# A change to a kernel

A Trainium2 kernel in raw Bass. Each change is traced through the code before it is run; then its result is given, and at the end why.

## The inputs

From the reference program:

~~~python
kernel_name = 'mk_conv_attn_hybrid_d2_conv_nchw256_r4_57004c'
~~~

The reference program's inputs, by name, type and shape:

~~~text
x: float32 [8, 64, 56, 56]
L0_conv_weight: float32 [64, 576]
L1_attn_Wq: float32 [64, 64]
L1_attn_bq: float32 [64]
L1_attn_Wk: float32 [64, 64]
L1_attn_bk: float32 [64]
L1_attn_Wv: float32 [64, 64]
L1_attn_bv: float32 [64]
L1_ffn_gate_w: float32 [64, 16]
L1_ffn_gate_b: float32 [16]
L1_ffn_w1: float32 [16, 64, 128]
L1_ffn_w2: float32 [16, 64, 128]
L1_ffn_w3: float32 [16, 128, 64]
~~~

## The kernel

This version passes the check below. Parts that the changes do not touch are left out, as marked.

~~~python
import concourse.bass as bass
from concourse import mybir
from contextlib import ExitStack
f32 = mybir.dt.float32
f32r = mybir.dt.float32r
i32 = mybir.dt.int32
u32 = mybir.dt.uint32
ALU = mybir.AluOpType
ACT = mybir.ActivationFunctionType
AX = mybir.AxisListType
BATCHES, CHANNELS, SIDE = 8, 64, 56
TOKENS = SIDE * SIDE
ROWS = 8
CHUNK = ROWS * SIDE
CHUNKS = TOKENS // CHUNK
ALL = BATCHES * CHUNKS
TILE = 112
PER = CHUNK // TILE
TILES = TOKENS // TILE
PAD = SIDE + 2
TAPS = 9
EXPERTS, HIDDEN, TOP = 16, 128, 2
SLOTS = 128
SORTED_MOST = TOP * TOKENS // SLOTS + EXPERTS - 1
SLICE = -(-SORTED_MOST // CHUNKS)
PAIRS = SLICE // 2
# ... lines 27 to 30 left out
FX_PARTS = ((0, 3), (3, PAIRS))
OCOLS = CHANNELS + 1
GN_EPS, LN_EPS = 1e-5, 1e-5
ONE = 1
# ... lines 35 to 46 stand in the diff
EXPERT_STEPS_ALONE = sorted(
    (at + 4 * g, order, name, g) for g in range(PAIRS) for at, order, name in
# ... lines 49 to 55 stand in the diff
class Link:
    def __init__(self, engine, sem, start):
        self.engine, self.sem, self.start, self.count = engine, sem, start, 0
    def __call__(self, instruction, apart=False):
# ... lines 60 to 62 left out
class At:
    def __init__(self, u, c):
        self.u, self.c, self.static = u, c, isinstance(c, int)
        self.n = CHUNKS * u + c
        self.attends = 0 <= u < BATCHES
        self.ahead = self.attends and not (u == BATCHES - 1 and self.static and c == CHUNKS - 1)
        self.next_u = u + 1 if self.static and c == CHUNKS - 1 else u
        self.next_c = 0 if self.static and c == CHUNKS - 1 else c + 1
    def index(self, stage):
        first = CHUNKS * self.u - LAG[stage] + (self.c if self.static else 1)
        last = first if self.static else first + CHUNKS - 3
        if last < 0:
            return 0
        if first >= ALL:
            return ALL
        return CHUNKS * self.u - LAG[stage] + self.c
    def active(self, stage):
        if stage == "held":
            return self.attends
        if stage == "stats":
            return 0 <= self.u + 2 < BATCHES
        first = CHUNKS * self.u - LAG[stage] + (self.c if self.static else 1)
        return 0 <= first < ALL
    def batch(self, stage):
        return (CHUNKS * self.u - LAG[stage] + (self.c if self.static else 1)) // CHUNKS
    def pair_count(self):
        return LAST_PAIRS if self.static and self.chunk("experts") == CHUNKS - 1 else PAIRS
    def pairs_before(self):
        index = self.index("experts")
        if isinstance(index, int):
            return index // CHUNKS * ALL_PAIRS + index % CHUNKS * PAIRS
        return self.batch("experts") * ALL_PAIRS + self.chunk("experts") * PAIRS
    def chunk(self, stage):
        return self.index(stage) - CHUNKS * self.batch(stage)
# ... lines 97 to 105 left out
def build(nc, x, conv_w, wq, bq, wk, bk, wv, bv, gate_w, gate_b, w1, w2, w3, out):
# ... lines 107 to 114 left out
    with ctx:
        def sb(name, shape, dt=f32):
            return ctx.enter_context(nc.sbuf_tensor(name, shape, dt))
        def pb(name, shape, dt=f32):
            return ctx.enter_context(nc.psum_tensor(name, shape, dt))
        ident = sb("ident", [128, 128])
        pair_mean = sb("pair_mean", [128, 128])
        before = sb("before", [TILE, TILE])
# ... lines 123 to 127 left out
        tile_f = sb("tile_f", [TILE, SORTED_TILES])
        not_first = sb("not_first", [TILE, EXPERTS * TILES])
        raw_w = sb("raw_w", [128, TAPS * CHANNELS])
        raw_a = sb("raw_a", [CHANNELS, 3, CHANNELS])
# ... lines 132 to 141 stand in the diff
        gate_s = sb("gate_s", [128, EXPERTS])
        gate_bb = sb("gate_bb", [TILE, EXPERTS])
        x_st = sb("x_st", [128, CHUNK])
        gn_stats = sb("gn_stats", [128, CHUNKS, 6])
        gn_mv = sb("gn_mv", [128, 2])
        gn_mean, gn_d, gn_q, gn_e, gn_var, gn_rstd, gn_bias = [
            sb(f"gn_{n}", [128, 1]) for n in ("mean", "d", "q", "e", "var", "rstd", "bias")]
# ... lines 149 to 152 left out
        x_conv = sb("x_conv", [128, CHUNK])
        tok = sb("tok", [TILE, TILES, CHANNELS])
        tok_held = sb("tok_held", [TILE, PER, CHANNELS])
        ln_s = sb("ln_s", [TILE, 4, PER])
        ln2_s = sb("ln2_s", [TILE, 4, PER])
        ln_c = sb("ln_c", [TILE, PER, CHANNELS])
        ln2_c = sb("ln2_c", [TILE, PER, CHANNELS])
# ... lines 160 to 172 stand in the diff
        xn2_now = sb("xn2_now", [TILE, PER, 128])
        xn2T = sb("xn2T", [128, CHUNK])
        logit = sb("logit", [TILE, PER, EXPERTS])
# ... lines 176 to 180 left out
        gates = sb("gates", [TILE, 4, 2, TILES])
# ... lines 182 to 208 left out
        first_st = sb("first_st", [128, 2 * CHUNK])
        spare = (first_st[:], w3s[:].rearrange("p e c -> p (e c)"),
                 fx[:].rearrange("p t a c -> p (t a c)"))
        first_image = [at[:, half * CHUNK:(half + 1) * CHUNK] for at in spare for half in range(2)] + [x_st[:]]
# ... lines 213 to 216 left out
        out_s = sb("out_s", [CHANNELS, CHUNK])
        ps_s = [pb(f"ps_s{i}", [128, 512]) for i in range(2)]
        ps_m = [pb(f"ps_m{i}", [128, 512]) for i in range(2)]
        ps_o = pb("ps_o", [128, 512])
        ps_x = pb("ps_x", [128, 512])
        ps_y = pb("ps_y", [128, 512])
        ps_z = pb("ps_z", [128, 512])
        started = ctx.enter_context(nc.semaphore("started"))
        names = """weights_in w12_in w_twice wt_done wt_ready w_link aug_link aug_ready qk_prod_done qk_hi_ready qk_ready consts pool_chain
# ... lines 226 to 229 left out
            qa_ready max_done max_red maxneg_ready shiftT_done shift_ready s_done p_ready pv_done
            z_ready outp_done o_link o_used t_out_dma
            ln2_link r_var r_rstd r_xn_ready r_t_done r_t_ready logit_done r_link gates_link logit_used gate_d_ready gate_e_ready
            gate_ready picks_ready total_done total_ready rank_done rank_ready rt_link slots_ready experts_ready
            slot_to_ready row_ready held scattered fx_a_in fx_b_in fx_t_done fx_hi_ready fx_lo_ready h_done th_ready f_link hid_ready ht_done
# ... lines 235 to 238 left out
        def cols(c):
            return bass.ds(c * CHUNK, CHUNK)
# ... lines 241 to 249 left out
        def _(sp):
            sp.wait_ge(started, 1)
            for half in range(2):
                for c in range(CHUNKS):
                    sp.dma_start(first_image[c][64 * half:64 * half + 64, :], x_v[0, :, c * CHUNK:(c + 1) * CHUNK])\
                        .then_inc(s["image_in"], 16)
            for half in range(2):
# ... lines 257 to 263 stand in the diff
            sp.dma_start(gate_s[0:CHANNELS, :], gate_w).then_inc(s["weights_in"], 16)
            def load_halo(b, c, first, rows, count):
                wait_apart(sp, s["xconv_ready"], ONE + count)
                for half in range(2):
                    sp.dma_start(xh[64 * half:64 * half + 64, rows, :].rearrange("p h w -> p (h w)"),
                                 x_v[b, :, bass.ds(first * SIDE, (rows.stop - rows.start) * SIDE)])\
                        .then_inc(s["xh_in"], 16)
            def load_slice(at, part):
                nxt = At(at.next_u, at.next_c) if at.static else None
                active, b, c, count = (at.active("experts"), at.batch("experts"), at.chunk("experts") + 1, PAIRS) \
                    if nxt is None else \
                    (nxt.active("experts"), nxt.batch("experts"), nxt.chunk("experts"), nxt.pair_count())
                first, last = FX_PARTS[part]
                if active and first < count:
                    if part == 0:
                        wait_apart(sp, s["scattered"], ZEROS + (b + 1) * (16 * TOP * TILES))
                    if at.active("experts"):
                        wait_apart(sp, s["fx_t_done"], ONE + at.pairs_before() + min(last, at.pair_count()))
                    last = min(last, count)
                    for twice in range(2):
                        sp.dma_start(fx[:, 2 * first:2 * last, twice, :],
                                     sorted_x[b % 2][bass.ds((c * SLICE + 2 * first) * SLOTS, 2 * (last - first) * SLOTS)]
                                     .rearrange("(t p) c -> p t c", p=SLOTS)).then_inc((s["fx_a_in"], s["fx_b_in"])[part], 16)
            def store_out(at):
                k = at.index("combine")
                wait_apart(sp, s["out_ready"], ONE + k + 1)
                sp.dma_start(out_v[at.batch("combine"), :, cols(at.chunk("combine"))], out_s[:]).then_inc(s["stored"], 16)
            def body(at, following=None):
                if at.active("stats") and at.u > -2:
                    n = at.n + 2 * CHUNKS
                    wait_apart(sp, s["stats_done"], ONE + n)
                    for half in range(2):
                        sp.dma_start(x_st[64 * half:64 * half + 64, :], x_v[at.u + 2, :, cols(at.c)])\
                            .then_inc(s["x_st_in"], 16)
                if at.active("combine"):
                    k = at.index("combine")
# ... lines 300 to 318 left out
                if at.active("pre") and following is not None:
                    b, c, rows = following
# ... lines 321 to 327 left out
                if at.active("experts"):
                    many = 2 * at.pair_count()
                    wait_apart(sp, s["fy_ready"], ONE + at.pairs_before() + at.pair_count())
                    if at.batch("experts") >= 2:
                        wait_apart(sp, s["gathered"], ZEROS + (at.batch("experts") - 1) * (16 * TOP * TILES))
# ... lines 333 to 348 left out
        def _(pool):
# ... lines 350 to 355 left out
            chain = Link(pool, s["pool_chain"], 0)
            chain(g.memset(ident[:], 0.0))
            chain(g.affine_select(out=ident[:], in_=ident[:], compare_op=ALU.not_equal, fill=1.0, base=0,
                                  pattern=[[-1, 128]], channel_multiplier=1))
            chain(g.memset(pair_mean[:], 0.5))
            pm = pair_mean[:].rearrange("p (j k) -> p j k", k=2)
            chain(g.affine_select(out=pm, in_=pm, compare_op=ALU.is_ge, fill=0.0, base=0,
                                  pattern=[[-2, 64], [0, 2]], channel_multiplier=1))
            chain(g.affine_select(out=pm, in_=pm, compare_op=ALU.is_ge, fill=0.0, base=1,
                                  pattern=[[2, 64], [0, 2]], channel_multiplier=-1))
            chain(g.memset(ones[:], 1.0))
            chain(g.affine_select(out=before[:], in_=ones[:], compare_op=ALU.is_gt, fill=0.0, base=0,
                                  pattern=[[1, TILE]], channel_multiplier=-1))
            chain(g.memset(minus_half[:], -0.5))
            for first, last in FX_PARTS:
                for j in range(2 * (last - first)):
                    chain(g.memset(digit[:, 2 * first + j:2 * first + j + 1], float(EXPERTS ** j)))
            chain(g.iota(expert_i[:], pattern=[[1, EXPERTS]], base=0, channel_multiplier=0))
            chain(g.iota(tile_i[:], pattern=[[SLOTS, SORTED_TILES]], base=0, channel_multiplier=0))
            chain(g.tensor_copy(expert_f[:], expert_i[:]))
            chain(g.tensor_copy(tile_f[:], tile_i[:]))
            chain(g.memset(not_first[:], 1.0))
            chain(g.memset(not_first[:].rearrange("p (e t) -> p e t", t=TILES)[:, :, 0:1], 0.0))
            for part in (xg_hi, xg_lo):
# ... lines 380 to 391 stand in the diff
            chain(g.memset(fy[:], 0.0))
            g.memset(gn_q[:], 0.0).then_inc(s["consts"], 1)
            for p in range(2):
# ... lines 395 to 400 left out
            def scatter(at):
                m, b = at.index("scatter"), at.batch("scatter")
# ... lines 403 to 407 left out
                g.tensor_copy(slot_to[:], slot[:, b % 4, :, tiles(at.chunk("scatter"))]).then_inc(s["slot_to_ready"], 1)
# ... lines 409 to 415 left out
            def gather(at):
                k, b = at.index("combine"), at.batch("combine")
                wait_apart(pool, s["fy_out"], ONE + (b + 1) * CHUNKS * 16)
                wait_apart(pool, s["c_ready"], ONE + k)
                g.tensor_copy(slot_of[:], slot[:, b % 4, :, tiles(at.chunk("combine"))]).then_inc(s["slot_of_ready"], 1)
# ... lines 421 to 426 left out
            def norm1(at):
                wait_apart(pool, s["ln_var"], ONE + at.index("pre") + 1)
                g.tensor_tensor(ln_s[:, 3, :], ln_s[:, 2, :], minus_half[0:TILE, :], ALU.pow).then_inc(s["ln_rstd"], 1)
            def norm2(at):
                wait_apart(pool, s["r_var"], ONE + at.index("post") + 1)
# ... lines 432 to 441 left out
        def _(act):
            a = nc.scalar
            act.wait_ge(started, 1)
            def normed(at):
                n, rows = at.index("pre"), halo(at)
                act.wait_ge(s["gn_scale_ready"], ONE + at.batch("pre") + 1)
# ... lines 448 to 451 left out
            def hold(at):
                wait_apart(act, s["o_used"], ONE + at.n)
                a.activation(tok_held[:], tok[:, tiles(at.c), :], ACT.Copy).then_inc(s["held"], 1)
            def tokens(at):
                n = at.index("pre")
                if at.attends:
                    act.wait_ge(s["held"], ONE + at.n + 1)
# ... lines 459 to 462 left out
            def turned(at):
                n = at.index("pre")
                act.wait_ge(s["xt_done"], ONE + n + 1)
                a.activation(k_a[at.batch("pre") % 2][:, cols(at.c)], ps_y[:, 0:CHUNK], ACT.Copy).then_inc(s["k_ready"], 1)
            def turned2(at):
# ... lines 468 to 470 left out
                a.activation(xn2T[:], ps_y[:, 0:CHUNK], ACT.Copy).then_inc(s["r_t_ready"], 1)
            def gate_exp(at):
# ... lines 473 to 475 left out
                a.activation(gate_e[:], gate_d[:], ACT.Exp).then_inc(s["gate_e_ready"], 1)
            def combined(at):
                k = at.index("combine")
                act.wait_ge(s["c_t_done"], ONE + k + 1)
                act.wait_ge(s["stored"], ONE + k * 16)
                a.activation(out_s[:], ps_y[0:CHANNELS, 0:CHUNK], ACT.Copy).then_inc(s["out_ready"], 1)
            def expert(at, name, pair):
                f = at.pairs_before() + pair
                if name == "fx":
                    act.wait_ge(s["fx_t_done"], ONE + f + 1)
                    act.wait_ge(s["h_done"], ONE + f)
                    a.activation(fx_hi[:], ps_z[:, 0:2 * SLOTS], ACT.Copy).then_inc(s["fx_hi_ready"], 1)
                elif name == "hidden":
                    act.wait_ge(s["h_done"], ONE + f + 1)
                    act.wait_ge(s["hid_ready"], ONE + f)
                    a.activation(th[:], ps_x[:].rearrange("p (t m h) -> p t m h", t=2, m=2)[:, :, 0, :],
                                 ACT.Tanh, scale=0.5).then_inc(s["th_ready"], 1)
                elif name == "turn":
                    act.wait_ge(s["ht_done"], ONE + f + 1)
                    act.wait_ge(s["y_done"], ONE + f)
                    a.activation(hidT[:], (ps_z if at.attends else ps_m[0])[:, 0:2 * SLOTS], ACT.Copy).then_inc(s["ht_ready"], 1)
                elif name == "down":
# ... lines 498 to 500 left out
                    a.activation(fy[:, 2 * pair:2 * pair + 2, :],
                                 (ps_x if at.attends else ps_m[1])[:, 0:2 * CHANNELS].rearrange("p (t c) -> p t c", c=CHANNELS),
                                 ACT.Copy, scale=0.5).then_inc(s["fy_ready"], 1)
            events = {"normed": normed, "hold": hold, "tokens": tokens, "turned": turned,
                      "turned2": turned2, "gate_exp": gate_exp, "combined": combined}
            def next_queries(n):
                act.wait_ge(s["q_done"], ONE + n + 1)
                a.activation(q_a[:, bass.ds(n % 2, 1), :].rearrange("p a c -> p (a c)"), ps_y[:, 0:CHUNK], ACT.Copy)\
                    .then_inc(s["qa_ready"], 1)
            def next_shift(n):
                wait_apart(act, s["shiftT_done"], ONE + n + 1)
                a.activation(q_a[0:1, bass.ds(n % 2, 1), :].rearrange("p a c -> p (a c)"), ps_y[0:1, 0:CHUNK], ACT.Copy)\
                    .then_inc(s["shift_ready"], 1)
            def body(at):
# ... lines 515 to 525 stand in the diff
                    for step, _, name, pair in (EXPERT_STEPS if at.attends else EXPERT_STEPS_ALONE):
                        if step == i and at.active("experts") and pair < at.pair_count():
# ... lines 528 to 534 stand in the diff
                    next_shift(0)
            iterations(act, body)
        @block.vector
# ... lines 538 to 544 stand in the diff
            hi = k_a[0][:, 0:512]
            minus = lambda m, many: raw_a[:, m, 0:1].to_broadcast([CHANNELS, many])
# ... lines 547 to 554 stand in the diff
                                         taps[:, m, :].unsqueeze(1).to_broadcast([128, 2, CHANNELS]))
                last.then_inc(s["w_twice"], 1)
                dve.wait_ge(s["wt_done"], ONE + g + 1)
                many = min(4, TAPS - 4 * g)
                to = wT[:, 4 * g:4 * g + many, :].rearrange("p a b -> p (a b)")
                v.tensor_copy(to[0:64, :], ps_x[0:64, 0:128 * many])
                v.tensor_copy(hi[64:128, 0:128 * many], ps_x[64:128, 0:128 * many]).then_inc(s["w_link"], 1)
                dve.wait_ge(s["w_link"], ONE + g + 1)
                v.tensor_tensor(to[64:128, :], ps_x[64:128, 0:128 * many], hi[64:128, 0:128 * many].bitcast(f32),
# ... lines 564 to 570 stand in the diff
                                   op0=ALU.mult, op1=ALU.subtract).then_inc(s["qk_ready"], 1)
            def expert_weights(pair):
                dve.wait_ge(s["w12_in"], ONE + (pair + 1) * 4 * 16)
                for m, raw in enumerate((th, up)):
                    to = w12[:, bass.ds(pair * 2, 2), m * HIDDEN:(m + 1) * HIDDEN]
                    hi = w_hi[:].rearrange("p (e h) -> p e h", h=HIDDEN)
                    v.tensor_copy(to[0:64], raw[0:64])
                    v.tensor_copy(hi[64:128], raw[64:128]).then_inc(s["w12_link"], 1)
                    dve.wait_ge(s["w12_link"], ONE + pair * 3 + 2 * m + 1)
                    last = v.tensor_tensor(to[64:128], raw[64:128], hi[64:128].bitcast(f32), ALU.subtract)
# ... lines 581 to 585 left out
            def layer_norm(link, source, var_sem, ln_c, ln_s):
                link(v.tensor_reduce(ln_s[:, 0, :], source, AX.X, ALU.add))
                link(v.tensor_scalar(ln_s[:, 1, :], ln_s[:, 0, :], 1.0 / CHANNELS, None, ALU.mult))
                link(v.tensor_tensor(ln_c[:], source, ln_s[:, 1, :].unsqueeze(2).to_broadcast([TILE, PER, CHANNELS]),
                                     ALU.subtract))
# ... lines 591 to 594 left out
            def stats(at):
# ... lines 596 to 610 left out
            def deviation(b):
# ... lines 612 to 617 left out
            def scale(b):
                link = Link(dve, s["gn_link"], b * 4 + 3)
                dve.wait_ge(s["gn_var_done"], ONE + b + 1)
                v.tensor_scalar(gn_var[:], ps_y[:, 1:2], GN_EPS, None, ALU.add).then_inc(s["gn_var_ready"], 1)
# ... lines 622 to 624 left out
            def normed(at):
                n, rows = at.index("pre"), halo(at)
# ... lines 627 to 629 left out
                v.tensor_copy(xg_hi[inner], xg_f[:, rows, :]).then_inc(s["xg_hi_ready"], 1)
# ... lines 631 to 638 left out
            def conv(at):
# ... lines 640 to 645 left out
            def norm1(at):
# ... lines 647 to 649 left out
            def apply1(at):
# ... lines 651 to 666 left out
            def reduces(n, which):
                for m in which:
                    dve.wait_ge(s["max_done"], ONE + n * TILES + (m + 1))
                    v.tensor_reduce(max_part[:, m % PER, m // PER:m // PER + 1],
                                    ps_m[m % 2][0:TILE, 0:CHUNK], AX.X, ALU.max).then_inc(s["max_red"], 1)
# ... lines 672 to 675 left out
            def attended(at):
# ... lines 677 to 679 left out
                dve.wait_ge(s["held"], ONE + r + 1)
# ... lines 681 to 683 left out
                for j in range(PER):
                    last = v.scalar_tensor_tensor(
# ... lines 686 to 689 left out
            def rows(at):
                m = at.index("scatter")
                dve.wait_ge(s["scattered"], ZEROS + m * (16 * TOP * PER))
                v.tensor_copy(row_now[:], xn2[:, tiles(at.chunk("scatter")), :]).then_inc(s["row_ready"], 1)
            def norm2(at):
# ... lines 695 to 697 left out
            def apply2(at):
                r = at.index("post")
                if at.active("scatter"):
                    dve.wait_ge(s["row_ready"], ONE + at.index("scatter") + 1)
                dve.wait_ge(s["r_rstd"], ONE + r + 1)
                for to in (xn2[:, tiles(at.chunk("post")), :], xn2_now[:, :, 0:CHANNELS]):
                    last = v.tensor_tensor(to, ln2_c[:], ln2_s[:, 3, :].unsqueeze(2).to_broadcast([TILE, PER, CHANNELS]),
                                           ALU.mult)
                last.then_inc(s["r_xn_ready"], 1)
            def gate(at):
                r, b, here = at.index("post"), at.batch("post"), tiles(at.chunk("post"))
# ... lines 709 to 719 left out
                v.tensor_tensor(gate_d[:], top8[:, :, 1], top8[:, :, 0], ALU.subtract).then_inc(s["gate_d_ready"], 1)
                link(last)
                link(v.tensor_copy(top_f[:], top8_i[:, :, 0:TOP]))
                for m, pick in enumerate((pick1, pick2)):
                    last = v.tensor_tensor(pick[:, :, here].rearrange("p e t -> p t e"),
# ... lines 725 to 728 left out
                r, b, here = at.index("post"), at.batch("post"), tiles(at.chunk("post"))
# ... lines 730 to 739 left out
            def route_total(b, link):
                dve.wait_ge(s["total_done"], ONE + b + 1)
                v.tensor_copy(flat3(in_tile), ps_y[0:TILE, 0:EXPERTS * TILES]).then_inc(s["total_ready"], 1)
                dve.wait_ge(s["total_ready"], ONE + b + 1)
            def route_rank(b, link):
# ... lines 745 to 748 left out
                v.tensor_tensor(flat3(upto), flat3(upto), ps_y[0:TILE, 0:EXPERTS * TILES], ALU.add).then_inc(s["rank_ready"], 1)
                dve.wait_ge(s["rank_ready"], ONE + b + 1)
            def route_runs(b, link):
                shift = SLOTS.bit_length() - 1
# ... lines 753 to 797 left out
            def combine(at):
                k, b = at.index("combine"), at.batch("combine")
# ... lines 800 to 802 left out
                for m, got in enumerate((got1, got2)):
                    last = v.tensor_tensor(got[:], got[:], gates[:, b % 4, m, tiles(at.chunk("combine"))].unsqueeze(2)
# ... lines 805 to 809 left out
            events = {"normed": normed, "convolved": conv, "norm1": norm1,
                      "apply1": apply1, "residual": attended, "rows": rows, "norm2": norm2, "apply2": apply2, "picked": gate,
                      "gates": gates_of, "combine": combine,
                      "stats": stats, "deviation": last_of_image(deviation), "scale": last_of_image(scale)}
            def body(at):
                routes = at.static and at.c == 0 and at.active("post")
                b = at.batch("post")
                done = 0
                link = Link(dve, s["rt_link"], b * 25)
                for i in range(TILES):
                    if at.ahead:
# ... lines 821 to 823 left out
                    for step, stage, name in STEPS:
                        if step == i and name in events and at.active(stage):
                            events[name](at)
                    for step, _, name, pair in (EXPERT_STEPS if at.attends else EXPERT_STEPS_ALONE):
                        if step == i and at.active("experts") and pair < at.pair_count():
# ... lines 829 to 831 left out
                    if routes and i == 14:
                        route_pick(b)
                    if routes and i in ROUTE:
# ... lines 835 to 841 stand in the diff
                    next_queries(0)
                    reduces(0, range(TILES))
                    max_total(0)
# ... lines 845 to 847 left out
        def _(pe):
            t = nc.tensor
            pe.wait_ge(started, 1)
            pe.wait_ge(s["consts"], ONE + 1)
            twice = xg_f[:].rearrange("p h w -> p (h w)")
# ... lines 853 to 859 stand in the diff
                    pe.wait_ge(s["w_twice"], ONE + m // 4 + 1)
                    pe.wait_ge(s["wt_ready"], ONE + m // 4)
                last = t.transpose(ps_x[:, 128 * (m % 4):128 * (m % 4) + 128], twice[:, m % 4 * 128:m % 4 * 128 + 128], ident[:])
# ... lines 863 to 866 left out
            def maxima(n, u, which):
                for m in which:
# ... lines 869 to 877 left out
                    t.matmul(ps_m[m % 2][0:TILE, 0:CHUNK],
                             q_a[:, bass.ds(n % 2, 1), j * TILE:(j + 1) * TILE].rearrange("p a c -> p (a c)"),
                             k_a[u % 2][:, kb * CHUNK:(kb + 1) * CHUNK], start=True, stop=True).then_inc(s["max_done"], 1)
            def shift(n):
                pe.wait_ge(s["maxneg_ready"], ONE + n + 1)
                for j in range(PER):
                    last = t.transpose(ps_y[:, j * TILE:(j + 1) * TILE],
                                       max_neg[:, j:j + 1].to_broadcast([TILE, 128]), ident[0:TILE, 0:TILE])
                last.then_inc(s["shiftT_done"], 1)
            def scores(at, i):
                p = at.u % 2
                if i == 0:
                    pe.wait_ge(s["shift_ready"], ONE + at.n + 1)
                    pe.wait_ge(s["q_ready"], ONE + at.n + 1)
                if i >= 2:
                    pe.wait_ge(s["p_ready"], ONE + at.n * TILES + (i - 1))
                keys, now = slice(i * TILE, (i + 1) * TILE), bass.ds(at.n % 2, 1)
                t.matmul(ps_s[i % 2][0:TILE, 0:CHUNK], k_a[p][:, keys], q_a[:, now, :].rearrange("p a c -> p (a c)"),
# ... lines 896 to 907 stand in the diff
                def take(self, *readers):
                    for name, count in self.readers:
                        wait_apart(pe, s[name], ONE + count)
                    self.readers = list(readers)
            bank_x, bank_y, bank_z, bank_turn, bank_down = Bank(), Bank(), Bank(), Bank(), Bank()
            def conv(at):
                n = at.index("pre")
                bank_z.take(("xconv_ready", n + 1))
                pe.wait_ge(s["xg_lo_ready"], ONE + n + 1)
                for k in range(TAPS):
                    for part in (xg_hi, xg_lo):
                        last = t.matmul(ps_z[:, 0:CHUNK], wT[:, k, :], part[:, k // 3:k // 3 + ROWS, k % 3:k % 3 + SIDE],
                                        start=(k == 0 and part is xg_hi), stop=(k == TAPS - 1 and part is xg_lo))
                last.then_inc(s["conv_done"], 1)
            def tokens(at):
                n = at.index("pre")
                bank_y.take(("tok_ready", n + 1))
                wait_apart(pe, s["xconv_ready"], ONE + n + 1)
                for j in range(PER):
                    last = t.transpose(ps_y[0:TILE, j * 128:(j + 1) * 128], x_conv[:, j * TILE:(j + 1) * TILE], ident[:])
                last.then_inc(s["tt_done"], 1)
            def turned(at):
                n = at.index("pre")
                bank_y.take(("k_ready", n + 1))
                pe.wait_ge(s["xn_ready"], ONE + n + 1)
                for j in range(PER):
                    last = t.transpose(ps_y[:, j * TILE:(j + 1) * TILE],
                                       xn[:, j, :, :].bitcast(f32).rearrange("p a b -> p (a b)"),
                                       ident[0:TILE, 0:TILE])
                last.then_inc(s["xt_done"], 1)
            def queries(n, u, c):
                bank_y.take(("q_ready", n + 1))
                pe.wait_ge(s["k_ready"], ONE + n + 1)
                t.matmul(ps_y[:, 0:CHUNK], qk_hi[:], k_a[u % 2][:, cols(c)], start=True, stop=False)
                t.matmul(ps_y[:, 0:CHUNK], qk_lo[:], k_a[u % 2][:, cols(c)], start=False, stop=True).then_inc(s["q_done"], 1)
            def attended(at):
                r = at.index("post")
                bank_y.take(("o_used", r + 1))
                pe.wait_ge(s["z_ready"], ONE + r + 1)
                for j in range(PER):
                    last = t.matmul(ps_y[0:TILE, j * OCOLS:(j + 1) * OCOLS], z_s[:, j * TILE:(j + 1) * TILE], w_out[:],
                                    start=True, stop=True)
                last.then_inc(s["outp_done"], 1)
            def turned2(at):
# ... lines 952 to 957 left out
            def gate(at):
# ... lines 959 to 964 left out
            def combined(at):
# ... lines 966 to 971 left out
            def mean(at):
                if at.static and at.c == CHUNKS - 1:
# ... lines 974 to 976 left out
                    t.matmul(ps_y[:, 0:1], pair_mean[:], gn_mv[:, 0:1], start=True, stop=True).then_inc(s["gn_mean_done"], 1)
            def variance(at):
                if at.static and at.c == CHUNKS - 1:
                    b = at.u + 2
                    pe.wait_ge(s["gn_dev_ready"], ONE + b + 1)
                    t.matmul(ps_y[:, 1:2], pair_mean[:], gn_e[:], start=True, stop=True).then_inc(s["gn_var_done"], 1)
            flat_picks = picks[:].rearrange("p e t -> p (e t)")
            def route_total(b):
                bank_y.take(("total_ready", b + 1))
                pe.wait_ge(s["picks_ready"], ONE + b + 1)
                t.matmul(ps_y[0:TILE, 0:EXPERTS * TILES], ones[:], flat_picks, start=True, stop=True).then_inc(s["total_done"], 1)
            def route_rank(b):
                bank_y.take(("rank_ready", b + 1))
                t.matmul(ps_y[0:TILE, 0:EXPERTS * TILES], before[:], flat_picks, start=True, stop=True).then_inc(s["rank_done"], 1)
            picked = {}
            def expert(at, name, pair):
                f = at.pairs_before() + pair
                if name == "fx":
                    if pair == FX_PARTS[0][0]:
                        pe.wait_ge(s["fx_a_in"], ONE + (at.index("experts") + 1) * 32)
                    if pair == FX_PARTS[1][0]:
                        pe.wait_ge(s["fx_b_in"], ONE + (at.batch("experts") * (CHUNKS - 1) + at.chunk("experts") + 1) * 32)
                    if pair == 0:
                        pe.wait_ge(s["w3_in"], ONE + 16)
                        pe.wait_ge(s["experts_ready"], ONE + at.batch("experts") + 1)
# ... lines 1002 to 1013 left out
                elif name == "hidden":
                    bank_x.take(("hid_ready", f + 1))
                    pe.wait_ge(s["fx_lo_ready"], ONE + f + 1)
                    for j in range(2):
                        for part in (fx_hi, fx_lo):
                            last = t.matmul(ps_x[:, j * 2 * HIDDEN:(j + 1) * 2 * HIDDEN], part[:, j * SLOTS:(j + 1) * SLOTS],
                                            w12[:, bass.ds(picked[2 * pair + j], 1), :].rearrange("p a b -> p (a b)"),
                                            start=(part is fx_hi), stop=(part is fx_lo))
                    last.then_inc(s["h_done"], 1)
                elif name == "turn":
                    (bank_z if at.attends else bank_turn).take(("ht_ready", f + 1))
                    pe.wait_ge(s["hid_ready"], ONE + f + 1)
                    for j in range(2):
                        last = t.transpose((ps_z if at.attends else ps_m[0])[:, j * SLOTS:(j + 1) * SLOTS], hid[:, j, :],
                                           ident[:])
                    last.then_inc(s["ht_done"], 1)
                elif name == "down":
                    (bank_x if at.attends else bank_down).take(("fy_ready", f + 1))
                    pe.wait_ge(s["ht_ready"], ONE + f + 1)
                    for j in range(2):
                        last = t.matmul((ps_x if at.attends else ps_m[1])[:, j * CHANNELS:(j + 1) * CHANNELS], hidT[:, j * SLOTS:(j + 1) * SLOTS],
                                        w3s[:, bass.ds(picked[2 * pair + j], 1), :].rearrange("p a b -> p (a b)"),
                                        start=True, stop=True)
                    last.then_inc(s["y_done"], 1)
            events = {"conv": conv, "tokens": tokens, "turned": turned,
                      "attended": attended, "turned2": turned2, "gate": gate, "combined": combined, "mean": mean,
                      "variance": variance}
            def body(at):
                pre, post, k = (at.index(n) for n in ("pre", "post", "combine"))
                bank_x.readers = [("fy_ready", at.pairs_before())]
                bank_z.readers = [("ht_ready", at.pairs_before()), ("xconv_ready", pre)]
                bank_turn.readers = [("ht_ready", at.pairs_before()), ("max_red", ALL * TILES)]
                bank_down.readers = [("fy_ready", at.pairs_before()), ("max_red", ALL * TILES)]
                bank_y.readers = [] if at.attends and not (at.static and at.c == 0) else \
                    [("k_ready", pre), ("logit_used", post), ("out_ready", k),
                     ("rank_ready", min(max(at.u - (at.static and at.c == 0), 0), BATCHES)),
                     ("gn_var_ready", min(max(at.u + 2, 0), BATCHES))]
                routes = at.static and at.c == 0 and at.active("post")
                done = 0
                for i in range(TILES):
                    if at.attends:
                        scores(at, i)
# ... lines 1056 to 1063 stand in the diff
                    if i == NEXT_QUERIES and at.ahead:
                        queries(at.n + 1, at.next_u, at.next_c)
                    for step, stage, name in STEPS:
                        if step == i and name in events and at.active(stage):
                            events[name](at)
# ... lines 1069 to 1085 stand in the diff
                    bank_y.take()
                    shift(0)
            iterations(pe, body)
def max_reach(i):
    return min(TILES, max(0, -(-(i - MAX_FROM + 1) * TILES // (MAX_TO - MAX_FROM))))
# ... lines 1091 to 1105 left out
~~~

## The check

Each version is built for the chip and then run in the instruction-level simulator with its race detector on. The run must end, and the outputs must be finite and agree with the reference within bounds. A version can fail by a data race, a semaphore race, a deadlock, NaN or inf, wrong values, a read of memory that it has not written, or a refusal by the build. The simulator fills memory that was never written with NaN and refuses most reads of bytes that still belong to an earlier tile. The race detector takes semaphore waits and drains, with what follows from them, as order. Queue order serves between TensorE's matmuls and transposes, except in the row-tile case below; on another engine it does not order a compute instruction's write after an earlier compute instruction's read, whatever the distance. It also counts as data races, when nothing orders them, two engines on one PSUM bank and 32-partition quadrant, reads included; two matmuls from different row tiles of one tiling mode into one bank and quadrant; and two Pool instructions in which different Q7 cores both read or both write the same 16 partitions, the cores being counted from each operand's start partition. A wait on an engine's compute instruction covers its earlier compute instructions. Most reads of SBUF or PSUM bytes last written under another tensor's name are refused, padding included.

## Change 1, to the kernel above

~~~diff
--- before.py
+++ after.py
@@ -35,12 +35,12 @@
 ZEROS = 16 * CHUNKS
 assert SLICE % 2 == 0 and TOKENS % CHUNK == 0 and 0 < LAST_PAIRS <= FX_PARTS[0][1]
 LAG = {"pre": -CHUNKS, "post": 1, "scatter": 1 + CHUNKS, "experts": 1 + 2 * CHUNKS, "combine": 1 + 3 * CHUNKS}
-STEPS = [(2, "post", "attended"), (2, "pre", "normed"), (3, "post", "residual"), (3, "post", "norm2"),
-         (3, "scatter", "rows"), (4, "held", "hold"), (4, "pre", "conv"), (4, "pre", "convolved"), (5, "post", "apply2"),
-         (6, "post", "turned2"), (7, "pre", "tokens"), (8, "pre", "norm1"),
-         (9, "post", "gate"), (10, "post", "picked"), (11, "post", "gate_exp"), (11, "pre", "apply1"),
-         (12, "post", "gates"), (13, "pre", "turned"), (19, "combine", "combine"), (21, "combine", "combined"), (23, "stats", "stats"),
-         (24, "stats", "mean"), (25, "stats", "deviation"), (26, "stats", "variance"), (27, "stats", "scale")]
+STEPS = [(2, "pre", "normed"), (3, "scatter", "rows"),
+         (4, "post", "attended"), (4, "post", "residual"), (4, "post", "norm2"), (4, "pre", "conv"), (4, "pre", "convolved"),
+         (6, "held", "hold"), (6, "post", "apply2"), (7, "pre", "tokens"), (8, "post", "turned2"), (8, "pre", "norm1"),
+         (10, "post", "gate"), (11, "post", "picked"), (12, "post", "gate_exp"), (12, "pre", "apply1"),
+         (13, "post", "gates"), (14, "pre", "turned"), (19, "combine", "combine"), (21, "combine", "combined"), (21, "stats", "stats"),
+         (22, "stats", "mean"), (23, "stats", "deviation"), (24, "stats", "variance"), (25, "stats", "scale")]
 EXPERT_STEPS = sorted(
     (at + 5 * g, order, name, g) for g in range(PAIRS) for at, order, name in
     ((1, 1, "fx"), (1, 2, "fx_low"), (3, 3, "hidden"), (3, 4, "gated"), (5, 0, "turn"), (7, 2, "down")))
@@ -49,7 +49,11 @@
     ((0, 0, "fx"), (0, 1, "fx_low"), (3, 0, "hidden"), (3, 1, "gated"), (5, 0, "turn"), (8, 1, "down")))
 NEXT_QUERIES = 0
 KEYS = slice(1, CHANNELS)
-MAX_FROM, MAX_TO = 2, 27
+MAX_FROM, MAX_TO = 2, 25
+GROUP = 4
+Z_AFTER = 2
+PROBS = 8
+SHIFT = 26
 def wait_apart(engine, sem, value):
     engine.wait_ge(sem, value)
     engine.nop(nofuse=True)
@@ -132,10 +136,10 @@
         wT = sb("wT", [128, TAPS, 128], f32r)
         wq_a = sb("wq_a", [CHANNELS, 2, CHANNELS])
         wk_a = sb("wk_a", [CHANNELS, 2, CHANNELS])
-        wv_a = sb("wv_a", [CHANNELS, CHANNELS])
+        wv_a = sb("wv_a", [CHANNELS, 2, CHANNELS])
         qk_hi = sb("qk_hi", [128, 128], f32r)
         qk_lo = sb("qk_lo", [128, 128], f32r)
-        w_out = sb("w_out", [OCOLS, OCOLS])
+        w_out = sb("w_out", [128, OCOLS])
         w_hi = sb("w_hi", [128, 2 * HIDDEN], f32r)
         w12 = sb("w12", [128, EXPERTS, 2 * HIDDEN], f32r)
         w3s = sb("w3s", [HIDDEN, EXPERTS, CHANNELS])
@@ -160,13 +164,13 @@
         ln_q = sb("ln_q", [TILE, PER, CHANNELS])
         xn = sb("xn", [TILE, PER, 2, CHANNELS], f32r)
         k_a = [sb(f"k_a{p}", [128, TOKENS], f32r) for p in range(2)]
-        v_s = [sb(f"v_s{p}", [TILE, TILES, OCOLS]) for p in range(2)]
+        v_s = [sb(f"v_s{p}", [TILE, TILES, CHANNELS]) for p in range(2)]
         q_a = sb("q_a", [128, 2, CHUNK], f32r)
         q_b = sb("q_b", [128, 2, CHUNK], f32r)
-        prob = [sb(f"prob{i}", [TILE, CHUNK]) for i in range(4)]
+        prob = [sb(f"prob{i}", [TILE, CHUNK]) for i in range(PROBS)]
         max_part = sb("max_part", [TILE, PER, CHUNKS])
         max_neg = sb("max_neg", [TILE, PER])
-        z_s = sb("z_s", [OCOLS, CHUNK])
+        z_s = sb("z_s", [128, CHUNK])
         row_inv = sb("row_inv", [TILE, PER])
         t_now = sb("t_now", [TILE, PER, CHANNELS])
         xn2 = sb("xn2", [TILE, TILES, CHANNELS])
@@ -257,7 +261,7 @@
                 sp.dma_start(raw_w[64 * half:64 * half + 64, :], conv_w).then_inc(s["weights_in"], 16)
             for m, w in enumerate((wq, wk, wv)):
                 sp.dma_start(raw_a[:, m, :], w).then_inc(s["weights_in"], 16)
-            for to, bias in ((wq_a[:, 0, 0:1], bq), (wk_a[:, 1, 0:1], bk), (wv_a[:, 0:1], bv)):
+            for to, bias in ((wq_a[:, 0, 0:1], bq), (wk_a[:, 1, 0:1], bk), (wv_a[:, 0, 0:1], bv), (wv_a[:, 1, 0:1], bv)):
                 sp.dma_start(to, bias.rearrange("(c a) -> c a", a=1)).then_inc(s["weights_in"], 16)
             sp.dma_start(gate_bb[:], gate_b.rearrange("(a c) -> a c", a=1).partition_broadcast(TILE)
                          .rearrange("p a c -> p (a c)")).then_inc(s["weights_in"], 16)
@@ -380,12 +384,12 @@
                 chain(g.memset(part[:].bitcast(f32), 0.0))
             for p in range(2):
                 chain(g.memset(v_s[p][:, :, 0:1], 1.0))
-                chain(g.memset(v_s[p][:, :, CHANNELS:OCOLS], 0.0))
             chain(g.memset(xn[:, :, :, 0:1].bitcast(f32), 1.0))
             chain(g.memset(wq_a[:, 1, 0:1], 0.0))
             chain(g.memset(wk_a[:, 0, 0:1], 0.0))
             chain(g.memset(w_out[:], 0.0))
-            chain(g.memset(w_out[0:1, CHANNELS:OCOLS], 1.0))
+            for half in range(2):
+                chain(g.memset(w_out[64 * half:64 * half + 1, CHANNELS:OCOLS], 1.0))
             chain(g.memset(gate_s[CHANNELS:128, :], 0.0))
             chain(g.memset(xn2_now[:, :, CHANNELS:128], 0.0))
             chain(g.memset(t_out[:, :, CHANNELS:128], 0.0))
@@ -515,11 +519,11 @@
                 for i in range(TILES):
                     if at.attends:
                         act.wait_ge(s["s_done"], ONE + at.n * TILES + (i + 1))
-                        a.activation(prob[i % 4][:], ps_s[i % 2][0:TILE, 0:CHUNK], ACT.Exp).then_inc(s["p_ready"], 1)
-                    if i == 0 and at.active("post"):
+                        a.activation(prob[(at.n * TILES + i) % PROBS][:], ps_s[i % 2][0:TILE, 0:CHUNK], ACT.Exp).then_inc(s["p_ready"], 1)
+                    if i == Z_AFTER and at.active("post"):
                         act.wait_ge(s["pv_done"], ONE + at.index("post") * TILES + TILES)
                         act.wait_ge(s["outp_done"], ONE + at.index("post"))
-                        a.activation(z_s[:], ps_o[0:OCOLS, 0:CHUNK], ACT.Copy).then_inc(s["z_ready"], 1)
+                        a.activation(z_s[:], ps_o[:, 0:CHUNK], ACT.Copy).then_inc(s["z_ready"], 1)
                     for step, stage, name in STEPS:
                         if step == i and name in events and at.active(stage):
                             events[name](at)
@@ -528,7 +532,7 @@
                             expert(at, name, pair)
                     if i == NEXT_QUERIES and at.ahead:
                         next_queries(at.n + 1)
-                    if i == TILES - 1 and at.ahead:
+                    if i == SHIFT and at.ahead:
                         next_shift(at.n + 1)
                 if at.u == -1 and at.static and at.c == CHUNKS - 1:
                     next_queries(0)
@@ -538,7 +542,7 @@
         def _(dve):
             v = nc.vector
             dve.wait_ge(started, 1)
-            dve.wait_ge(s["weights_in"], ONE + 16 * 10)
+            dve.wait_ge(s["weights_in"], ONE + 16 * 11)
             dve.wait_ge(s["consts"], ONE + 1)
             taps = raw_w[:, 0:TAPS * CHANNELS].rearrange("p (c k) -> p k c", k=TAPS)
             twice = xg_f[:].rearrange("p h w -> p (h w)")[:, 0:512]
@@ -547,8 +551,8 @@
             for twin in range(2):
                 v.tensor_tensor(wq_a[:, twin, KEYS], raw_a[:, 0, KEYS], minus(0, CHANNELS - 1), ALU.subtract)
                 v.tensor_tensor(wk_a[:, twin, KEYS], raw_a[:, 1, KEYS], minus(1, CHANNELS - 1), ALU.subtract)
-            v.tensor_tensor(wv_a[:, KEYS], raw_a[:, 2, KEYS], minus(2, CHANNELS - 1), ALU.subtract)\
-                .then_inc(s["aug_ready"], 1)
+                last = v.tensor_tensor(wv_a[:, twin, KEYS], raw_a[:, 2, KEYS], minus(2, CHANNELS - 1), ALU.subtract)
+            last.then_inc(s["aug_ready"], 1)
             for g in range(3):
                 for m in range(4 * g, min(4 * g + 4, TAPS)):
                     last = v.tensor_copy(twice[:, m % 4 * 128:m % 4 * 128 + 128].rearrange("p (a b) -> p a b", a=2),
@@ -564,7 +568,7 @@
                                 ALU.subtract).then_inc(s["wt_ready"], 1)
                 dve.wait_ge(s["wt_ready"], ONE + g + 1)
             dve.wait_ge(s["qk_prod_done"], ONE + 1)
-            v.tensor_copy(w_out[0:CHANNELS, 0:CHANNELS], ps_y[0:CHANNELS, 128:128 + CHANNELS])
+            v.tensor_copy(w_out[:, 0:CHANNELS], ps_y[:, 128:128 + CHANNELS])
             v.tensor_scalar(qk_hi[:], ps_y[:, 0:128], 0.125, None, ALU.mult).then_inc(s["qk_hi_ready"], 1)
             dve.wait_ge(s["qk_hi_ready"], ONE + 1)
             v.scalar_tensor_tensor(out=qk_lo[:], in0=ps_y[:, 0:128], scalar=0.125, in1=qk_hi[:].bitcast(f32),
@@ -835,7 +839,7 @@
                         ROUTE[i](b, link)
                     if i == NEXT_QUERIES and at.ahead:
                         next_queries(at.n + 1)
-                    if i == TILES - 1 and at.ahead:
+                    if i == MAX_TO and at.ahead:
                         max_total(at.n + 1)
                 assert not routes or link.count == 25, link.count
                 if at.u == -1 and at.static and at.c == CHUNKS - 1:
@@ -853,7 +857,7 @@
             pe.wait_ge(s["aug_ready"], ONE + 1)
             t.matmul(ps_y[:, 0:128], wq_a[:].rearrange("p a c -> p (a c)"), wk_a[:].rearrange("p a c -> p (a c)"),
                      start=True, stop=True)
-            t.transpose(ps_y[0:CHANNELS, 128:128 + CHANNELS], wv_a[:], ident[0:CHANNELS, 0:CHANNELS])\
+            t.transpose(ps_y[:, 128:128 + CHANNELS], wv_a[:].rearrange("p a c -> p (a c)"), ident[0:CHANNELS, 0:CHANNELS])\
                 .then_inc(s["qk_prod_done"], 1)
             for m in range(TAPS):
                 if m % 4 == 0:
@@ -896,12 +900,14 @@
                          start=True, stop=False)
                 t.matmul(ps_s[i % 2][0:TILE, 0:CHUNK], k_a[p][:, keys], q_b[:, now, :].rearrange("p a c -> p (a c)"),
                          start=False, stop=True).then_inc(s["s_done"], 1)
-            def weigh(at, i):
-                if i == 0:
-                    pe.wait_ge(s["z_ready"], ONE + at.n)
-                pe.wait_ge(s["p_ready"], ONE + at.n * TILES + (i + 1))
-                t.matmul(ps_o[0:OCOLS, 0:CHUNK], v_s[at.u % 2][:, i, :], prob[i % 4][:], start=(i == 0),
-                         stop=(i == TILES - 1)).then_inc(s["pv_done"], 1)
+            def weigh(n, u, first):
+                if first == 0:
+                    pe.wait_ge(s["z_ready"], ONE + n)
+                for i in range(first, first + GROUP):
+                    pe.wait_ge(s["p_ready"], ONE + n * TILES + (i + 1))
+                    side = 64 * (i % 2)
+                    t.matmul(ps_o[side:side + CHANNELS, 0:CHUNK], v_s[u % 2][:, i, :], prob[(n * TILES + i) % PROBS][:],
+                             start=(i < 2), stop=(i >= TILES - 2)).then_inc(s["pv_done"], 1)
             class Bank:
                 def __init__(self):
                     self.readers = []
@@ -1056,8 +1062,11 @@
                     reach = max_reach(i)
                     if at.ahead:
                         maxima(at.n + 1, at.next_u, range(done, min(done + 1, reach)))
-                    if at.attends and i >= 2:
-                        weigh(at, i - 2)
+                    first = i - 1 - GROUP
+                    if i % GROUP == 1 and first >= 0 and at.attends:
+                        weigh(at.n, at.u, first)
+                    if i == 1 and at.active("post"):
+                        weigh(at.index("post"), at.batch("post"), TILES - GROUP)
                     if at.ahead:
                         maxima(at.n + 1, at.next_u, range(min(done + 1, reach), reach))
                         done = reach
@@ -1069,17 +1078,13 @@
                     for step, _, name, pair in (EXPERT_STEPS if at.attends else EXPERT_STEPS_ALONE):
                         if step == i and at.active("experts") and pair < at.pair_count():
                             expert(at, name, pair)
+                    if i == SHIFT and at.ahead:
+                        bank_y.take()
+                        shift(at.n + 1)
                     if routes and i == 15:
                         route_total(at.batch("post"))
                     if routes and i == 16:
                         route_rank(at.batch("post"))
-                if at.attends:
-                    weigh(at, TILES - 2)
-                if at.ahead:
-                    bank_y.take()
-                    shift(at.n + 1)
-                if at.attends:
-                    weigh(at, TILES - 1)
                 if at.u == -1 and at.static and at.c == CHUNKS - 1:
                     queries(0, 0, 0)
                     maxima(0, 0, range(TILES))
~~~

### Trace

1. The hunks, in order.
 - STEPS: "attended", "residual", "norm2" move to 4, "hold" and "apply2" to 6. Later steps shift, and the stats steps now end at 25.
 - Constants: `MAX_TO` 27 to 25; new `GROUP = 4`, `Z_AFTER = 2`, `PROBS = 8`, `SHIFT = 26`.
 - Buffers: `wv_a` gets two copies, `w_out` 128 rows, `v_s` 64 columns, `prob` 8 tiles, `z_s` 128 rows.
 - SP: one more bias DMA. Pool: memsets of `v_s` and `w_out`.
 - ACT: `prob` index from `at.n`; z copied at i = 2 over 128 partitions; `next_shift` at i = 26.
 - DVE: wait of 11 DMAs, two `wv_a` subtracts, `w_out` copy of 128 rows, `max_total` at 25.
 - PE: 128-wide transpose of `wv_a`; `weigh(n, u, first)` in groups of 4, into two halves of `ps_o`; shift at 26; tail weighs removed.

2. Constants: TOKENS = 3136, CHUNK = 448, CHUNKS = 7, PER = 4, TILES = 28. Does the weight count match? DMAs on `weights_in`: 2 for `raw_w`, 3 for `raw_a`, 4 biases, 1 `gate_bb`, 1 `gate_s`: 11. The wait `ONE + 16 * 11` agrees.

3. Space: `prob` grows by 4 tiles of 448 fp32, 7168 bytes per partition. `v_s` shrinks by 28 * 4 * 2 = 224 bytes. `wv_a` grows by 256 bytes. `w_out` and `z_s` keep their bytes per partition, only using more partitions. The total cannot be formed, since many declarations are left out.

4. Output projection weights. `t.transpose(ps_y[:, 128:192], wv_a as [64, 128], ident[0:64, 0:64])` puts both copies in partitions 0-63 and 64-127. `wv_a[:, twin, 0]` comes from the bias DMAs and the rest from the two subtracts; the second subtract carries `aug_ready`, and the two write disjoint columns. `w_out[:, 0:64]` is copied for all 128 rows; column 64 is 1 in rows 0 and 64 by memsets starting at 0 and 64. Thus z @ w_out sums both halves, and column 64 sums the two exp totals (column 0 of `v_s` is 1.0). The arithmetic holds.

5. `weigh` writes `ps_o[side:side + 64, 0:448]` with side 0 or 64. The output is one bank, quadrants 0-1 or 2-3. `start=(i < 2)` gives one start per half; the Trainium skill's PSUM page makes a first matmul clear only the quadrants it writes, so tile 1's start leaves tile 0's bits. Both halves use the same 112 input rows, so they are column tiles rather than different row tiles, which may share a bank. `stop` falls on tiles 26 and 27. This closes.

6. Order of the groups on PE. At i = 5, 9, 13, 17, 21, 25, `first` = 0, 4, 8, 12, 16, 20. The last group 24-27 runs at i = 1 of the next step, through "post" (LAG 1). ACT at i = 2 waits `pv_done` for all 28 tiles and copies `ps_o`; the next group 0 at i = 5 waits `z_ready`. No cycle: ACT has to make exps 24-27 before its i = 0 of the next step, needing scores that PE issued before i = 1. PE `attended` at 4 follows the z copy at 2. Closed.

7. Ring reuse: tile j + 8 overwrites j. Exp 8 waits `s_done` 9, which PE issues at i = 8, after group 0-3 at i = 5; exp 12 follows group 4-7 at i = 9. Across steps, n*28 mod 8 is 0 or 4 by parity: next tile 0 takes the slot of tile 20, weighed at i = 25; next tile 4 takes that of tile 24, weighed at i = 1. The score's completion covers the earlier matmuls. No race in the ring.

8. `v_s` reuse: at c = 0 the last group reads `v_s` of the previous batch, while "apply1" at 12 writes the same parity. PE issues `tokens` at 7 after the weighs at 1, and norm1/apply1 depend on the tokens. The lines of apply1 are left out, but that dependence closes the order.

9. Shift: `max_reach(25)` = min(28, ceil(24 * 28 / 23)) = min(28, 30) = 28, so all maxima are issued by i = 25; `max_total` at DVE i = 25, PE shift and ACT copy at i = 26 follow. "variance" at 24 and "scale" at 25 precede the shift's use of `ps_y`; the shift waits `maxneg_ready`, which DVE issues in iteration 25. The lines 821-823 and 672-675 are left out; whether "scale" in 25 comes before `max_total` is decided by the printed order: the STEPS loop precedes `if i == MAX_TO`. Closed.

10. The index itself. ACT: `prob[(at.n * TILES + i) % PROBS][:]`; PE: `prob[(n * TILES + i) % PROBS][:]`. `prob` is a Python list, `[sb(...) for i in range(PROBS)]`. Is `at.n` always an int? `self.n = CHUNKS * u + c`, `self.static = isinstance(c, int)`. The class has a non-static case in which `first` uses c = 1 and `last = first + CHUNKS - 3`, so c runs over 1..5 as a loop value. `pairs_before` tests `isinstance(index, int)`, and `q_a[:, bass.ds(at.n % 2, 1), :]` addresses the parity of n through a dynamic slice rather than a plain index. `k_a[at.u % 2]` and `slot[:, b % 4, ...]` index by the batch, which is a Python int.

11. Does the expression collapse to a constant? The old `prob[i % 4]` used only the Python i, and 28 is a multiple of 4. Now 28 mod 8 = 4, so for u = 0, i = 0: c = 1 gives slot 4, c = 2 gives 56 mod 8 = 0, c = 3 gives 4. The slot depends on the runtime c and no single slot fits the loop body. A list subscript needs an integer, and a runtime expression is not one. ACT tracing the first attending non-static body (u = 0, c in 1..5) would stop at this line while the kernel is being built. The body of `iterations` lies in the left-out lines 97-105; the printed non-static branches would be dead if it unrolled c.

12. Weighing: every ordering, arithmetic and operand check closes. The one certain fault on the printed lines is a Python list subscripted by a loop-dependent slot, met during building before any simulation. The forecast is a refusal by the build; the remaining doubt is whether the hidden iteration passes plain ints.

Verdict before the run: the build refuses it (chance of passing: 24 in 100).

### Result

The version failed with a data race.

~~~text
PsumBankConflict: PSUM bank conflict (core 0): PE WRITE(ps_s1) and the earlier Activation READ(ps_s1) both use PSUM bank 1, partitions 0-31, and nothing orders them: the earlier instruction is Activation instruction #57 and engine PE is only synchronized with Activation instructions through #56.
Prior Instruction I-6288 : ACT Activation wait:S[s_done]>=29 out=[dt.float32@prob3_set:[[448, 112], [1, 448]]] in=[dt.float32@ps_s1_set:[[512, 112], [1, 448]], 0, 1, 0] func=ActivationFunctionType.Exp  update:S[p_ready]++1
Current Instruction I-25660 :  PE Matmult out=[dt.float32@ps_s1_set:[[512, 112], [1, 448]]] in=[dt.float32r@q_a_set+448:[[896, 128], [1, 448]], dt.float32r@k_a0_set+112:[[3136, 128], [1, 112]]] start_tensor_calc=True stop_tensor_calc=False tile_size=(128, 128) tile_position=(0, 0) 
~~~

## Trying a fix

PE's write of `ps_s1` conflicts with ACT's read of it. The ACT read waits `s_done` >= 29 = ONE + 28, so it is exp 27 of n = 0, into `prob3` (27 % 8). PE's matmul takes keys from column 112 and queries from parity 1: score 1 of n = 1. `scores` waits on `p_ready` only under `if i >= 2:`. Formerly the tail's `weigh(at, TILES - 1)` waited for exp 27 before the next step; the change removed it, and tiles 24-27 are now weighed at i = 1, after `scores(at, 1)`. Score 0 is covered: `shift_ready` comes from ACT's i = 26, after exp 26, likely instruction #56. A repair must order score 1 after exp 27. Waiting in `scores` does this and keeps the late group.

~~~diff
--- before.py
+++ after.py
@@ -894,5 +894,5 @@
                     pe.wait_ge(s["shift_ready"], ONE + at.n + 1)
                     pe.wait_ge(s["q_ready"], ONE + at.n + 1)
-                if i >= 2:
+                if i >= 1:
                     pe.wait_ge(s["p_ready"], ONE + at.n * TILES + (i - 1))
                 keys, now = slice(i * TILE, (i + 1) * TILE), bass.ds(at.n % 2, 1)
~~~

At i = 1 the wait is `ONE + at.n * TILES`, the count reached by exp 27 of the previous step; at n = 0 it is the starting count. Exp 27 needs score 27 and the shift of i = 26, both issued earlier on PE, so no cycle arises. Bank 0 stays covered through `shift_ready`. The remaining risk is a fault that this one hid, in the moved steps whose bodies are left out, since the run stopped early. Chance of passing: 77 in 100.

The patched version passed the check.

The run confirms that the wait at i = 1 closes the race and that the moved groups, steps and halves of `ps_o` pass together; the patched version was not run on a chip. The patch cures the fault and keeps the whole change. It gives up the start of score 1 before exp 27 ends, an overlap that was never allowed. Tile 0 needs no edit, since `shift_ready` orders it.

## Why change 1 failed

The rule that decides is the check's: a TensorE write and a ScalarE read in one PSUM bank and quadrant must be ordered by semaphore waits or drains, or by what follows from them. The Trainium skill's PSUM page agrees: where they overlap, the chip raises `PSUM_COLLISION` and the read mostly returns wrong data; that overlap was not run.

Before the change there were two orders for these banks. Besides the tail weigh, `next_shift` stood at i = `TILES - 1`, after exp 27 in ACT's order, so `shift_ready` covered both last exps. With `SHIFT = 26` it covers only exp 26.

The trace in hindsight. Steps 10 to 12 went wrong. They took `at.n` as a runtime value, from the non-static branches and the `bass.ds(at.n % 2, 1)` slices, and called the list subscript a certain fault. The build accepted the index. With `iterations` left out, the printed lines could not show it illegal.

The place not visited was `scores` with `if i >= 2:`. Step 6 followed `ps_o` across the step boundary and step 7 the `prob` ring, but neither followed `ps_s[i % 2]`. Step 1 listed "tail weighs removed" without the `p_ready` wait that went with them. Its "Later steps shift" is also too broad, though nothing turned on it: "tokens", "norm1", "combine" and "combined" keep their steps.

Step 9 closed the shift move on the maxima, `maxneg_ready` and `ps_y` alone, and did not ask which exps `shift_ready` had covered. Setting tile 1 of one step against tile 27 of the step before would have shown the race. Step 12's "every ordering" claim was therefore false.

To carry over. When a change moves or removes a wait, or moves a signal ahead of an access that it had covered, list every buffer that the wait or signal had ordered, and check the first trips' skipped waits (here `i >= 2`) against the last reads of the step before.
